# A change to a kernel

A Trainium2 kernel in raw Bass. Each change is traced through the code before it is run; then its result is given, and at the end why.

## The inputs

From the reference program:

~~~python
kernel_name = 'mk_gnn_preln_d4_gnn_r32_75fcd3'
~~~

The reference program's inputs, by name, type and shape:

~~~text
x: float32 [3125, 128]
src: int32 [100000]
dst: int32 [100000]
edge_type_16: int32 [100000]
edge_weight: float32 [100000]
L0_gnn_beta: float32 [1]
L0_gnn_eps: float32 [1]
L1_gnn_W1: float32 [128, 128]
L1_gnn_att_src1: float32 [4, 32]
L1_gnn_att_dst1: float32 [4, 32]
L1_gnn_b1: float32 [128]
L1_gnn_W2: float32 [128, 128]
L1_gnn_att_src2: float32 [4, 32]
L1_gnn_att_dst2: float32 [4, 32]
L1_gnn_b2: float32 [128]
L2_gnn_W: float32 [3, 128, 128]
L2_gnn_b: float32 [3, 128]
L2_gnn_gamma: float32 [3, 128]
L2_gnn_beta: float32 [3, 128]
L3_gnn_rel_weights: float32 [16, 128, 128]
L3_gnn_w_lin: float32 [128, 128]
L3_gnn_b_lin: float32 [128]
~~~

## The kernel

This version passes the check below. Parts that the changes do not touch are left out, as marked.

~~~python
from contextlib import ExitStack, contextmanager
import concourse.bass as bass
from concourse import mybir
FP32 = mybir.dt.float32
I32 = mybir.dt.int32
BF16 = mybir.dt.bfloat16
ALU = mybir.AluOpType
ACT = mybir.ActivationFunctionType
AX = mybir.AxisListType
P = 128
N_NODES, D = 3125, 128
N_EDGES = 100000
NT = -(-N_NODES // P)
NPAD = NT * P
LAST_ROWS = N_NODES - (NT - 1) * P
# ... lines 16 to 18 left out
CB = -(-NC_ // P)
# ... lines 20 to 29 left out
HEADS, HC = 4, 32
GROW3 = D + 4 * HEADS
N_RELS = 16
EPS = 1e-5
# ... lines 34 to 39 left out
SELECT = 20
# ... lines 41 to 44 left out
class Chain:
    def __init__(self, eng, sem, base=0):
        self.eng, self.sem, self.n, self.base = eng, sem, 0, base
    def __call__(self, ins):
        self.n += 1
        ins.then_inc(self.sem, 1)
        self.eng.wait_ge(self.sem, self.base + self.n)
# ... lines 52 to 60 left out
        def sb(name, shape, dt=FP32):
            return ctx.enter_context(nc.sbuf_tensor(f"{name}_{nc.next_id()}", shape, dt))
        def ps(name, shape, dt=FP32):
            return ctx.enter_context(nc.psum_tensor(f"{name}_{nc.next_id()}", shape, dt))
        def sem(name, for_pool_dma=False):
            s = nc.alloc_semaphore(f"{name}_{nc.next_id()}")
            if not for_pool_dma:
                sems.append(s)
            return s
        yield sb, ps, sem, (lambda: ctx.enter_context(nc.Block()))
def bc(ap, n):
    return ap.unsqueeze(len(ap.shape)).to_broadcast([*ap.shape, n])
def mid(ap, n):
    return ap.unsqueeze(1).to_broadcast([ap.shape[0], n, ap.shape[1]])
def at(i, n=1):
    return bass.ds(i, n)
def setup(nc, a, m):
    with phase(nc) as (sb, ps, sem, block_):
# ... lines 79 to 98 left out
        psum = ps("tp", [P, 2, 4, P])
        made, loaded, ends_in, cleared = sem("made"), sem("loaded"), sem("ends_in"), sem("cleared")
        keyed, spread = sem("keyed"), sem("spread")
# ... lines 102 to 105 left out
        stored, local, turned, taken, d_, b_in = sem("stored"), sem("local"), sem("turned"), sem("taken"), sem("d"), sem("b_in")
        block = block_()
# ... lines 108 to 110 left out
        def _(pool):
            kw = dict(allow_small_or_imprecise_dtypes=True)
# ... lines 113 to 132 left out
            for name, tile in (("src", raw[0]), ("dst", raw[1]), ("edge_type_16", raw[2]), ("edge_weight", w_raw)):
# ... lines 134 to 198 left out
        def _(pe):
            pe.wait_ge(local, 1)
            for b in range(CB):
                if b >= 2:
                    pe.wait_ge(taken, b - 1)
                for k in range(4):
                    last = nc.tensor.transpose(psum[:, b % 2, k, :], rec_pair[:, b, k * P:(k + 1) * P], m.ident[:, :])
                last.then_inc(turned, 1)
HEAD = 64
def cells(nc, m):
    with phase(nc) as (sb, ps, sem, block_):
# ... lines 210 to 212 left out
        ones, ones_b = sb("ones", [P, P]), sb("ones_b", [P, 1], BF16)
        of_tile = sb("of_tile", [P, CB, NT], BF16)
        tile_of = sb("tile_of", [P, NPP])
        before = sb("before", [P, CB * (CB + 1) // 2, P], BF16)
# ... lines 217 to 221 left out
        end, end_i = sb("end", [NT, NT]), sb("end_i", [NT, NT], I32)
        spread_base = sb("spread_base", [NT, NT, NT])
        first = sb("first", [P, CB, NT])
        row = [r.rearrange("p t f -> p (t f)")[0:1, 0:P * NT] for r in (m.acc[:, :, :], m.acc2[:, :, :])]
# ... lines 226 to 237 left out
        total, var, sq = sb("total", [P, NT]), sb("var", [P, NT]), sb("sq", [P, 2, D])
        centred, measured, bent = sem("centred"), sem("measured"), sem("bent")
        placed, var_ready, root, n2, root2, scattered = sem("placed"), sem("var_ready"), sem("root"), sem("n2"), sem("root2"), sem("scattered", True)
        empty = sb("empty", [P, NCH * 3 // 4])[:, :]
        psum = ps("rank", [P, 8, 512])
        tiles_in, numbered, split, totalled, counted, sized, summed, based, spread, offs, taken, ranked, select, d_ = (
# ... lines 244 to 250 left out
        block = block_()
        groups = [range(j, min(j + SELECT, P * b + P)) for b in range(CB) for j in range(P * b, P * b + P, SELECT)]
        per_block = -(-P // SELECT)
        @block.gpsimd
        def _(pool):
            nc.gpsimd.iota(kcol[:, :], [[P, KB]], 0, 1, allow_small_or_imprecise_dtypes=True)
            nc.gpsimd.iota(nowhere[:, :], [[0, CB], [P, P]], NOWHERE, 1, allow_small_or_imprecise_dtypes=True).then_inc(numbered, 1)
            nc.gpsimd.memset(empty, 1000.0).then_inc(filled, 1)
            pool.wait_ge(filled, 1)
            nc.gpsimd.memset(empty.rearrange("p (k c) -> p k c", c=3)[:, :, 2], 0.0).then_inc(blank, 1)
            pool.wait_ge(blanked, 64)
            pool.wait_ge(placed, 1)
            for j in range(HEAD):
                pool.indirect_dma_start(m.cells_dram[:, :], bass.IndirectOffsetOnAxis(ap=m.place[:, j:j + 1], axis=0), m.rec[:, j, :], None).then_inc(scattered, 16)
            pool.wait_ge(scattered, 16 * HEAD)
# ... lines 266 to 419 left out
        def _(pe):
# ... lines 421 to 438 left out
            flat = spread_base[:, :, :].rearrange("p a b -> p (a b)")
# ... lines 440 to 455 left out
    for gi, js in enumerate(SORTED):
# ... lines 457 to 465 left out
def source_tops(nc, m):
    RANGES = [(0, (KB - 1) * P), ((KB - 1) * P, NCH)]
    with phase(nc) as (sb, ps, sem, block_):
# ... lines 469 to 471 left out
        ev, rest, back = sb("ev", [P, P]), sb("rest", [P, P]), sb("back", [P, P])
# ... lines 473 to 481 left out
        psum = ps("alike", [P, 3, 8, P])
        tp = ps("tp", [P, 2, 512])
        moved = [sem(f"moved{g}", True) for g in range(R)]
        landed, made, tables_in, until_ready, until_out, until_in, rows_in0, rows_in1, prepped, stored, coded, code_turned = (
            sem(n) for n in ("landed", "made", "tables_in", "until_ready", "until_out", "until_in", "rows_in0", "rows_in1", "prepped", "stored", "coded", "code_turned"))
        rows_in, part_in = [rows_in0, rows_in1], [sem("part_in0"), sem("part_in1")]
        tiles_in, turned, copied, laid, peaked, seg_ready, seg_turned, seg_laid, spread, d_ = (
            sem(n) for n in ("tiles_in", "turned", "copied", "laid", "peaked", "seg_ready", "seg_turned", "seg_laid", "spread", "d"))
        block = block_()
        per_part = PART // 8
        @block.gpsimd
        def _(pool):
            nc.gpsimd.iota(shifts[:, :, :], [[1, BITS], [0, P]], 0, 0).then_inc(made, 1)
            sort_edges(nc, m, pool, moved, landed)
# ... lines 496 to 529 left out
        def _(dve):
# ... lines 531 to 585 left out
            flat = psum[:, :, :, :].rearrange("p r u e -> p (r u e)")
            split3(dve, step, v, flat[:, 0:NCH], [m.top_parts[:, :, k] for k in range(3)], all_rest[:, :], all_back[:, :])
        @block.scalar
        def _(act):
            for b in range(KB):
                act.wait_ge(turned, b + 1)
                cols = slice(b * P, (b + 1) * P)
                nc.scalar.activation(m.ends_col[:, :, cols], tp[:, b % 2, 0:2 * P].rearrange("p (c e) -> p c e", c=2), ACT.Copy)
                nc.scalar.activation(m.w_col[:, cols], tp[:, b % 2, 2 * P:3 * P], ACT.Copy).then_inc(copied, 1)
        @block.tensor
        def _(pe):
# ... lines 597 to 620 left out
            flat = psum[:, :, :, :].rearrange("p r u e -> p (r u e)")
# ... lines 622 to 625 left out
def edge_shares(nc, m):
    n_parts = NCH // PART
    with phase(nc) as (sb, ps, sem, block_):
# ... lines 629 to 631 left out
        psum = ps("tops", [P, 4, 512])
        row_in = [sem(f"row_in{k}") for k in range(3)]
        laid, told, summed, lowered, shared = (sem(n) for n in ("laid", "told", "summed", "lowered", "shared"))
        block = block_()
        @block.sync
        def _(sp):
            for q in range(n_parts):
                if q >= 3:
                    sp.wait_ge(laid, 4 * (q - 2))
                sp.dma_start(lo_row[q % 3][:, :], m.lo_dram[q * PART * P:(q + 1) * PART * P].rearrange("(o k) -> o k", o=1)
                             .to_broadcast([P, PART * P])).then_inc(row_in[q % 3], 16)
# ... lines 643 to 666 left out
        def _(act):
            for q in range(n_parts):
                act.wait_ge(lowered, q + 1)
                nc.scalar.activation(m.share_col[:, q * PART:(q + 1) * PART], gap[:, q % 2, :], ACT.Exp).then_inc(shared, 1)
        @block.tensor
        def _(pe):
            for q in range(n_parts):
                if q >= 4:
                    pe.wait_ge(summed, q - 3)
                for u in range(PART):
                    if u % 8 == 0:
                        pe.wait_ge(laid, 4 * q + u // 8 + 1)
                    last = nc.tensor.matmul(psum[:, q % 4, 3 * u:3 * u + 3], hot[q % 2][:, u * P:(u + 1) * P], m.top_parts[:, q * PART + u, :],
                                            start=True, stop=True)
                last.then_inc(told, 1)
TURNS = NCH // BB
RING = 3
STAGES = 4
HALVES = [range(c, min(c + 2, NCELLS)) for c in range(0, NCELLS, 2)]
def dense(nc, m):
    WIDTH = PLANES * P
    with phase(nc) as (sb, ps, sem, block_):
# ... lines 689 to 691 left out
        zeros_b, zeroed = sb("zeros_b", [P, 512], BF16), sem("zeroed")
        total = ps("total", [P, 8 * 512])
        spots = total[:, :].rearrange("p (s n) -> p s n", n=512)
        cleared, marked, summed, evicted, freed = (sem(n) for n in ("cleared", "marked", "summed", "evicted", "freed"))
        stored = [sem(f"stored{k}") for k in range(STAGES)]
        block = block_()
        @block.sync
        def _(sp):
            for i, cs in enumerate(HALVES):
                sp.wait_ge(evicted, i + 1)
                for c in cs:
                    d, t = c // NT, c % NT
                    sp.dma_start(m.ac_dram[t][:, :, d * P:(d + 1) * P], stage[:, i % STAGES, c % 2, :, :]).then_inc(stored[i % STAGES], 16)
            for k in range(STAGES):
                sp.wait_ge(stored[k], 16 * sum(len(cs) for cs in HALVES[k::STAGES]))
        @block.scalar
        def _(act):
# ... lines 709 to 711 left out
            end = end_of(0)
            for i, cs in enumerate(HALVES):
# ... lines 714 to 723 left out
                if i + 1 < len(HALVES) - 1:
                    end = end_of(i + 1)
# ... lines 726 to 733 left out
        def _(dve):
            v = nc.vector
            def mark(n):
# ... lines 737 to 739 left out
                v.tensor_tensor(to[:, b, :, 1, :], mid(m.iota[:, :], BB), bc(m.ends_col[:, 1, cols], P), ALU.is_equal).then_inc(marked, 1)
                v.tensor_tensor(from_[:, b, :, :], mid(m.iota[:, :], BB), bc(m.ends_col[:, 0, cols], P), ALU.is_equal).then_inc(marked, 1)
                dve.wait_ge(marked, 4 * n + 1)
                v.tensor_tensor(to[:, b, :, 0, :], to[:, b, :, 1, :], bc(m.w_col[:, cols], P), ALU.mult).then_inc(marked, 1)
                v.tensor_tensor(to[:, b, :, 2, :], to[:, b, :, 1, :], bc(m.share_col[:, cols], P), ALU.mult).then_inc(marked, 1)
            v.memset(fresh[:, :, :, :], 0.0).then_inc(cleared, 1)
            v.memset(zeros_b[:, :], 0.0).then_inc(cleared, 1)
            dve.wait_ge(cleared, 2)
            v.tensor_copy(fresh[:, 2, 1, :], m.ident[:, :])
            dve.wait_ge(zeroed, 1)
            v.tensor_copy(total[:, P:2 * P], m.ident[:, :]).then_inc(cleared, 1)
            v.sem_inc(freed, SPOTS)
            dve.wait_ge(cleared, 3)
# ... lines 753 to 755 left out
        def _(pe):
# ... lines 757 to 760 left out
            pe.wait_ge(cleared, 2)
# ... lines 762 to 764 left out
            pe.wait_ge(cleared, 3)
            word = word_of(0)
            need = need_of(word)
            for k in range(NCH // G):
# ... lines 769 to 773 left out
                for c in range(G):
                    u = (k * G + c) % BB
                    spot = pe.snap((word >> (3 * c)) & (SPOTS - 1), min_val=0, max_val=SPOTS - 1)
                    nc.tensor.matmul(spots[:, at(spot), 0:WIDTH].rearrange("p o n -> p (o n)"), from_[:, n % RING, u, :],
                                     to[:, n % RING, u, :, :].rearrange("p k d -> p (k d)"), start=False, stop=False, skip_group_check=True).then_inc(summed, 1)
# ... lines 779 to 785 left out
def l0_sum(nc, m):
    with phase(nc) as (sb, ps, sem, block_):
# ... lines 788 to 790 left out
        total = ps("total", [P, 8 * 512])
        strip_in = [sem(f"strip_in{k}") for k in range(L0_STRIPS)]
        d_, row_ready, used, closed, taken, flipped, based = (sem(n) for n in ("d", "row_ready", "used", "closed", "taken", "flipped", "based"))
        block = block_()
        blocks = [slice(k * 512, min(k * 512 + 512, NPAD)) for k in range(7)]
        groups = [range(t, min(t + 4, NT)) for t in range(0, NT, 4)]
        @block.sync
        def _(sp):
            for t in range(NT):
                if t >= L0_STRIPS:
                    sp.wait_ge(used, t - L0_STRIPS + 1)
                sp.dma_start(strip[:, t % L0_STRIPS, :], m.ac_dram[t][:, 2, :]).then_inc(strip_in[t % L0_STRIPS], 16)
        @block.vector
        def _(dve):
            v = nc.vector
            step = Chain(dve, d_)
            for t in range(NT):
                one = slice(t, t + 1)
                dve.wait_ge(strip_in[t % L0_STRIPS], 16 * (t // L0_STRIPS + 1))
                step(v.tensor_reduce(den[:, one], strip[:, t % L0_STRIPS, :], AX.X, ALU.add))
                step(v.scalar_tensor_tensor(den[:, one], den[:, one], 0.5, m.norm[:, one], ALU.max, ALU.mult))
                step(v.reciprocal(per_den[:, one], den[:, one]))
# ... lines 813 to 815 left out
            for g, tiles in enumerate(groups):
                dve.wait_ge(flipped, g + 1)
                cols = slice(g * 512, g * 512 + len(tiles) * P)
                into = m.x[:, tiles[0]:tiles[0] + len(tiles), :]
                step(v.tensor_tensor(into, into, total[:, cols].rearrange("p (t f) -> p t f", f=D), ALU.add))
        @block.scalar
        def _(act):
            for k, cols in enumerate(blocks):
                act.wait_ge(closed, k + 1)
                nc.scalar.activation(sums[:, cols], total[:, cols], ACT.Copy).then_inc(taken, 1)
        @block.tensor
        def _(pe):
            for t in range(NT):
                pe.wait_ge(row_ready, t + 1)
                for cols in blocks:
                    last = nc.tensor.matmul(total[:, cols], rows[:, t, :], strip[:, t % L0_STRIPS, cols], start=t == 0, stop=t == NT - 1)
                    if t == NT - 1:
                        last.then_inc(closed, 1)
                if t < NT - 1:
                    last.then_inc(used, 1)
            for g, tiles in enumerate(groups):
                pe.wait_ge(taken, g + 1)
# ... lines 838 to 881 stand in the diff
            for q, js in enumerate(groups):
                if q >= AHEAD:
                    pool.wait_ge(summed, q - AHEAD + 1)
# ... lines 885 to 911 stand in the diff
                pe.wait_ge(hot, gi + 1)
                for k, j in enumerate(js):
# ... lines 914 to 922 stand in the diff
        step(v.tensor_copy(part, rest))
# ... lines 924 to 972 stand in the diff
PIECE = HALF // 4
FLOOR = 3e38
def gat_layer(nc, m, weight, att_src, att_dst, bias, first):
    blocks = [slice(k * 512, min(k * 512 + 512, NPAD)) for k in range(7)]
    acc, acc2, h = (r.rearrange("p t f -> p (t f)") for r in (m.acc[:, :, :], m.acc2[:, :, :], m.h[:, :, :]))
    with phase(nc) as (sb0, ps0, sem0, block0):
        hw = sb0("hw", [P, NT, HEADS, 2 * HC])
        a_src, a_dst, b_row = sb0("a_src", [P, 2, NT, HEADS]), sb0("a_dst", [P, NT, HEADS]), sb0("b_row", [P, D])
        top = sb0("top", [P, NT, HEADS])
        att_rep = sb0("att_rep", [P, 3, HEADS, P])
        hwT = sb0("hwT", [P, NPAD])
        with phase(nc) as (sb, ps, sem, block_):
            w, att = sb("w", [P, D]), sb("att", [P, 2])
            low, high, att_h = sb("low", [P, HEADS]), sb("high", [P, HEADS]), sb("att_h", [P, 2, HEADS])
            psum = ps("proj", [P, 8, 512])
            w_in, att_in, d_, ready, done, taken, scored, noted, projected, laid = (
                sem(n) for n in ("w_in", "att_in", "d", "ready", "done", "taken", "scored", "noted", "projected", "laid"))
            block = block_()
            @block.sync
            def _(sp):
                sp.dma_start(w[:, :], weight).then_inc(w_in, 16)
                with nc.allow_non_contiguous_dma(reason="a number a partition"):
                    for k, v in enumerate((att_src, att_dst)):
                        sp.dma_start(att[:, k:k + 1], v.rearrange("h c -> (h c)").unsqueeze(1)).then_inc(att_in, 16)
                    sp.dma_start(b_row[:, :], row_of(bias)).then_inc(att_in, 16)
            @block.vector
            def _(dve):
                v = nc.vector
                step = Chain(dve, d_)
# ... lines 1002 to 1011 left out
                v.nop().then_inc(ready, 1)
                for t in range(NT):
                    dve.wait_ge(projected, t + 1)
                    v.tensor_copy(hw[:, t, :, 0:HC], psum[:, 2 + t % 4, 0:D].rearrange("p (h c) -> p h c", h=HEADS)).then_inc(laid, 1)
# ... lines 1016 to 1020 left out
            def _(act):
                for k, cols in enumerate(blocks):
                    act.wait_ge(done, k + 1)
                    nc.scalar.activation(hwT[:, cols], psum[:, k % 2, 0:cols.stop - cols.start], ACT.Copy).then_inc(taken, 1)
            @block.tensor
            def _(pe):
                pe.wait_ge(w_in, 16)
                for k, cols in enumerate(blocks):
                    if k >= 2:
                        pe.wait_ge(taken, k - 1)
                    nc.tensor.matmul(psum[:, k % 2, 0:cols.stop - cols.start], w[:, :], m.hT[:, cols], start=True, stop=True).then_inc(done, 1)
                for t in range(NT):
                    if t >= 4:
                        pe.wait_ge(laid, t - 3)
                    nc.tensor.matmul(psum[:, 2 + t % 4, 0:D], m.hT[:, t * P:(t + 1) * P], w[:, :], start=True, stop=True).then_inc(projected, 1)
                pe.wait_ge(taken, len(blocks))
                pe.wait_ge(ready, 1)
# ... lines 1038 to 1041 left out
        with phase(nc) as (sb, ps, sem, block_):
            row = sb("row", [P, HEADS, NPAD])
# ... lines 1044 to 1046 left out
            ones = sb("ones", [P, 1])
# ... lines 1048 to 1051 left out
            spread, taken, topped, masked = sem("spread"), sem("taken"), sem("topped"), sem("masked")
            mask_in, col_in, out = ([sem(f"{n}{k}") for k in range(2)] for n in ("mask_in", "col_in", "out"))
            ready, marked, turned, counted = (sem(n) for n in ("ready", "marked", "turned", "counted"))
            d_ = sem("d")
# ... lines 1056 to 1059 left out
            kind, into = (1, m.cnt) if first else (0, m.deg)
# ... lines 1061 to 1156 left out
BLOCKS = -(-HALF // P)
def gat_sums(nc, m, hw, a_src, b_row, top, att_rep, hwT):
# ... lines 1159 to 1161 left out
    acc, acc2, h_ = (r.rearrange("p t f -> p (t f)") for r in (m.acc[:, :, :], m.acc2[:, :, :], m.h[:, :, :]))
    with phase(nc) as (sb, ps, sem, block_):
        steep, flat = sb("steep", [P, 2, 2, HALF]), sb("flat", [P, 2, 2, HALF])
        count = sb("count", [P, 2, HALF])
        minus, diag = sb("minus", [P, P]), sb("diag", [P, BLOCKS, P])
        shared = sb("shared", [P, BLOCKS, P])
        both = shared[:, :, :].rearrange("p b n -> p (b n)")
# ... lines 1169 to 1174 left out
        psum = ps("sums", [P, 8, 512])
        peaked, exped, weighed, used = (sem(n) for n in ("peaked", "exped", "weighed", "used"))
        diag_made, lifted, laid = (sem(n) for n in ("diag_made", "lifted", "laid"))
        kept, across, shared_out, scaled, biased, split, curved, back, put = (
            sem(n) for n in ("kept", "across", "shared_out", "scaled", "biased", "split", "curved", "back", "put"))
        count_in = [sem(f"count_in{k}") for k in range(2)]
        block = block_()
# ... lines 1182 to 1193 left out
        def _(sp):
            for n in range(len(parts) * NT):
                h = parts[n // NT][0]
                if n >= 2:
                    sp.wait_ge(weighed, 2 * (n - 1))
                sp.dma_start(count[:, n % 2, :], m.ac_dram[n % NT][:, 1, h * HALF:(h + 1) * HALF]).then_inc(count_in[n % 2], 16)
        @block.scalar
        def _(act):
            def lay(j, r):
# ... lines 1203 to 1206 left out
                for q in (2 * pair, 2 * pair + 1):
                    into = (flat, steep)[kind][:, j % 2, kk, pieces[q]]
# ... lines 1209 to 1250 left out
        def _(dve):
            v = nc.vector
            def turn(j, kk):
                h, g = parts[j]
                tiles = slice(h * HALF // P, h * HALF // P + BLOCKS)
# ... lines 1256 to 1268 left out
            def scale(i):
                dve.wait_ge(shared_out, i + 1)
                v.tensor_tensor(by_block(y), across_view(i)[:, :, :, 0:HC], bc(share[:, :, :], HC), ALU.mult).then_inc(scaled, 1)
            def shift(i):
# ... lines 1273 to 1275 left out
                v.tensor_tensor(y2, y2, mid(b_row[:, g * 2 * HC:(g + 1) * 2 * HC], BLOCKS), ALU.add).then_inc(biased, 1)
# ... lines 1277 to 1315 left out
        def _(pe):
            def lift(j, r):
# ... lines 1318 to 1320 left out
                if r >= 2:
                    pe.wait_ge(laid, 16 * j + 2 * (r - 1))
# ... lines 1323 to 1331 left out
                last.then_inc(lifted, 1)
            def cross(i, bs):
                pe.wait_ge(kept, 4 * (i + 1))
                for b in bs:
                    w = min(P, HALF - b * P)
                    last = nc.tensor.transpose(psum[0:w, banks(i) + b // 4, b % 4 * P:(b % 4 + 1) * P], saved[:, b * P:b * P + w], m.ident[:, :])
                if bs[-1] == BLOCKS - 1:
                    last.then_inc(across, 1)
            def go_back(i, bs):
                pe.wait_ge(curved, i + 1)
                for b in bs:
                    w = min(P, HALF - b * P)
                    last = nc.tensor.transpose(psum[0:2 * HC, banks(i) + b // 4, b % 4 * P:b % 4 * P + w], y[0:w, b * 2 * HC:(b + 1) * 2 * HC], m.ident[0:w, 0:w])
                if bs[-1] == BLOCKS - 1:
                    last.then_inc(back, 1)
            for r in range(8):
                lift(0, r)
            for n in range(last_unit):
# ... lines 1350 to 1352 left out
                for q, piece in enumerate(pieces):
# ... lines 1354 to 1361 left out
                        cross(i - 1, range(9, BLOCKS))
                    if u == 17:
                        go_back(i - 1, range(0, 5))
                    if u == 18:
                        go_back(i - 1, range(5, 9))
                    if u == 19:
                        go_back(i - 1, range(9, BLOCKS))
                if i + 1 < len(parts) and 24 <= u < 40 and u % 2 == 0:
                    lift(i + 1, (u - 24) // 2)
# ... lines 1371 to 1418 stand in the diff
        w, xl = sb("w", [P, D]), sb("xl", [P, NT, D])
        strip = sb("strip", [P, STRIPS, NPAD])
        par = sb("par", [P, 3])
        pieces = [(s, min(s + 512, N_NODES)) for s in range(0, N_NODES, 512)]
        stats, mv = sb("stats", [P, len(pieces), 6]), sb("mv", [P, 2])
        scale, shift = sb("scale", [P, 1]), sb("shift", [P, 1])
        total = ps("total", [P, 8 * 512])
        w_in, p_in, done, taken, used, d_, var_ready, root = (
            sem(n) for n in ("w_in", "p_in", "done", "taken", "used", "d", "var_ready", "root"))
        strip_in = [sem(f"strip_in{k}") for k in range(STRIPS)]
        block = block_()
        blocks = [slice(k * 512, min(k * 512 + 512, N_NODES)) for k in range(7)]
        hT, lastT = m.hT[:, 0:N_NODES], m.lastT[:, 0:N_NODES]
        @block.sync
        def _(sp):
            sp.dma_start(w[:, :], weight).then_inc(w_in, 16)
            with nc.allow_non_contiguous_dma(reason="a number a partition"):
                for k, v in enumerate((b, gamma, beta)):
                    sp.dma_start(par[:, k:k + 1], v.unsqueeze(1)).then_inc(p_in, 16)
            for t in range(NT):
                if t >= STRIPS:
                    sp.wait_ge(used, t - STRIPS + 1)
                sp.dma_start(strip[:, t % STRIPS, :], m.ac_dram[t][:, 0, :]).then_inc(strip_in[t % STRIPS], 16)
        @block.tensor
        def _(pe):
            pe.wait_ge(w_in, 16)
            for t in range(NT):
                if t >= 4:
                    pe.wait_ge(taken, t - 3)
                nc.tensor.matmul(total[:, t % 4 * 512:t % 4 * 512 + D], m.hT[:, t * P:(t + 1) * P], w[:, :], start=True, stop=True).then_inc(done, 1)
            pe.wait_ge(taken, NT)
            for t in range(NT):
                pe.wait_ge(strip_in[t % STRIPS], 16 * (t // STRIPS + 1))
                into = strip[:, t % STRIPS, :]
                for cols in blocks:
                    last = nc.tensor.matmul(total[:, cols], xl[:, t, :], into[:, cols], start=t == 0, stop=t == NT - 1)
                last.then_inc(used, 1)
        @block.scalar
        def _(act):
            for t in range(NT):
                act.wait_ge(done, t + 1)
                nc.scalar.activation(xl[:, t, :], total[:, t % 4 * 512:t % 4 * 512 + D], ACT.Copy, scale=m.dinv[:, t:t + 1]).then_inc(taken, 1)
            act.wait_ge(var_ready, 1)
            nc.scalar.activation(scale[:, :], scale[:, :], ACT.Sqrt).then_inc(root, 1)
        @block.vector
        def _(dve):
# ... lines 1465 to 1476 left out
            v.tensor_scalar(scale[:, :], mv[:, 1:2], EPS, None, ALU.add).then_inc(var_ready, 1)
            dve.wait_ge(root, 1)
            step(v.reciprocal(scale[:, :], scale[:, :]))
            step(v.tensor_tensor(scale[:, :], scale[:, :], par[:, 1:2], ALU.mult))
            step(v.tensor_scalar(hT, lastT, mv[:, 0:1], scale[:, 0:1], ALU.subtract, ALU.mult))
            step(v.tensor_scalar(hT, hT, par[:, 2:3], 0.0, ALU.add, ALU.max))
def rgcn_table(nc, m, rel_weights):
    with phase(nc) as (sb, ps, sem, block_):
        w = sb("w", [P, N_RELS, D])
        rows = sb("rows", [P, 2, N_RELS, D])
        psum = ps("rel", [P, 2, 4, 512])
        w_in, done, taken = sem("w_in"), sem("done"), sem("taken")
        out = [sem("out0"), sem("out1")]
        block = block_()
        table = m.rel_dram.rearrange("(r t p) f -> t p r f", r=N_RELS, p=P)
        @block.sync
        def _(sp):
            sp.dma_start(w[:, :, :], rel_weights.rearrange("r i h -> i r h")).then_inc(w_in, 16)
            for t in range(NT):
                sp.wait_ge(taken, 4 * (t + 1))
                sp.dma_start(table[t], rows[:, t % 2, :, :]).then_inc(out[t % 2], 16)
            for k in range(2):
                sp.wait_ge(out[k], 16 * ((NT + 1 - k) // 2))
        @block.tensor
        def _(pe):
            pe.wait_ge(w_in, 16)
            for t in range(NT):
                for g in range(4):
                    if t >= 2:
                        pe.wait_ge(taken, 4 * (t - 2) + g + 1)
                    nc.tensor.matmul(psum[:, t % 2, g, :], m.hT[:, t * P:(t + 1) * P],
                                     w[:, 4 * g:4 * g + 4, :].rearrange("p r f -> p (r f)"), start=True, stop=True).then_inc(done, 1)
        @block.scalar
        def _(act):
            for t in range(NT):
                if t >= 2:
                    act.wait_ge(out[t % 2], 16 * (t // 2))
                for g in range(4):
# ... lines 1515 to 1546 stand in the diff
    m = Memory()
    with ExitStack() as ctx:
        def sb(name, shape, dt=FP32):
            return ctx.enter_context(nc.sbuf_tensor(name, shape, dt))
        m.iota, m.ident = sb("iota", [P, P]), sb("ident", [P, P])
        m.pcol = sb("pcol", [P, 1])
        m.beta, m.eps1 = sb("beta", [P, 1]), sb("eps1", [P, 1])
        m.x, m.h = sb("x", [P, NT, D]), sb("h", [P, NT, D])
        m.acc, m.acc2 = sb("acc", [P, NT, D]), sb("acc2", [P, NT, GROW3])
        m.dinv, m.cnt_inv, m.deg, m.cnt = (sb(n, [P, NT]) for n in ("dinv", "cnt_inv", "deg", "cnt"))
# ... lines 1557 to 1563 left out
        m.rel_dram = dram("rel_dram", [N_RELS * NPAD, D])
        m.first_dram, m.cell_dram = dram("first_dram", [NPP, NT]), dram("cell_dram", [4, NCH])
        m.cells_dram, m.ends_dram = dram("cells_dram", [P * NCH + P * P, 3]), dram("ends_dram", [NCELLS], I32)
        m.ac_dram = dram("ac_dram", [NT, P, PLANES, NPAD])
        m.mask_dram = dram("mask_dram", [NT, P, NPAD], BF16)
        m.tile_dram = dram("tile_dram", [NPP], I32)
        with ExitStack() as tables:
# ... lines 1571 to 1573 left out
            early_acc, early_acc2 = (r.rearrange("p t f -> p (t f)")[:, 0:2 * NCH].rearrange("p (k c) -> p k c", k=2) for r in (m.acc[:, :, :], m.acc2[:, :, :]))
# ... lines 1575 to 1580 left out
                setup(nc, a, m)
                m.rec, m.place = sb0("rec", [P, NPAIRS_PAD, 3]), sb0("place", [P, NPAIRS_PAD], I32)
                cells(nc, m)
                source_tops(nc, m)
            edge_shares(nc, m)
            dense(nc, m)
            l0_sum(nc, m)
        m.hT = sb("hT", [P, NPAD])
        if stop > 1:
# ... lines 1590 to 1618 stand in the diff
def kernel(**inputs):
    import numpy as _np
    import concourse.bacc as _bacc
    from concourse import mybir as _mybir
    from concourse.bass_utils import run_bass_kernel_spmd as _run
    nc = _bacc.Bacc("TRN2", target_bir_lowering=False, num_devices=1)
    arrays, args = {}, {}
    for name in _INS:
        v = _np.ascontiguousarray(inputs[name])
# ... lines 1628 to 1633 left out
~~~

## The check

Each version is built for the chip and then run in the instruction-level simulator with its race detector on. The run must end, and the outputs must be finite and agree with the reference within bounds. A version can fail by a data race, a semaphore race, a deadlock, NaN or inf, wrong values, a read of memory that it has not written, or a refusal by the build. The simulator fills memory that was never written with NaN and refuses most reads of bytes that still belong to an earlier tile.

## Change 1, to the kernel above

~~~diff
--- before.py
+++ after.py
@@ -838,44 +838,113 @@
                 for k, t in enumerate(tiles):
                     last = nc.tensor.transpose(total[:, g * 512 + k * P:g * 512 + (k + 1) * P], sums[:, t * P:(t + 1) * P], m.ident[:, :])
                 last.then_inc(flipped, 1)
-def layernorm_relu(nc, m, out):
+def norm_turn(nc, m, add, along):
+    groups = [range(t, min(t + 4, NT)) for t in range(0, NT, 4)]
+    columns = [slice(b * 512, min(b * 512 + 512, NPAD)) for b in range(7)]
     with phase(nc) as (sb, ps, sem, block_):
-        total, var = sb("total", [P, NT]), sb("var", [P, NT])
-        sq = sb("sq", [P, NT, D])
-        d_, var_ready, root = sem("d"), sem("var_ready"), sem("root")
+        stats, mv, rstd = sb("stats", [P, NT, 6]), sb("mv", [P, NT, 2]), sb("rstd", [P, NT])
+        came, went = ps("came", [P, 2, 4, P]), ps("went", [P, 2, 4, P])
+        back, added, measured, told, var_ready, root, normed, flipped, taken, d_ = (
+            sem(n) for n in ("back", "added", "measured", "told", "var_ready", "root", "normed", "flipped", "taken", "d"))
+        if along:
+            diag, ones = sb("diag", [P, NT, P]), sb("ones", [P, P])
+            pos, safe = sb("pos", [P, NT]), sb("safe", [P, NT])
+            row = ps("row", [P, 2, 512])
+            lifted, degree_root, spread, laid, row_taken = (sem(n) for n in ("lifted", "degree_root", "spread", "laid", "row_taken"))
         block = block_()
+        hT = m.hT[:, :].rearrange("p (t n) -> p t n", t=NT)
+        @block.tensor
+        def _(pe):
+            if add:
+                for g, tiles in enumerate(groups):
+                    if g >= 2:
+                        pe.wait_ge(added, g - 1)
+                    for k, t in enumerate(tiles):
+                        last = nc.tensor.transpose(came[:, g % 2, k, :], hT[:, t, :], m.ident[:, :])
+                    last.then_inc(back, 1)
+            if along:
+                pe.wait_ge(spread, 1)
+                flat = diag[:, :, :].rearrange("p t d -> p (t d)")
+                for b, cols in enumerate(columns):
+                    if b >= 2:
+                        pe.wait_ge(row_taken, b - 1)
+                    nc.tensor.matmul(row[:, b % 2, 0:cols.stop - cols.start], ones[:, :], flat[:, cols], start=True, stop=True).then_inc(laid, 1)
+            for g, tiles in enumerate(groups):
+                pe.wait_ge(normed, tiles[-1] + 1)
+                if g >= 2:
+                    pe.wait_ge(taken, g - 1)
+                for k, t in enumerate(tiles):
+                    last = nc.tensor.transpose(went[:, g % 2, k, :], m.h[:, t, :], m.ident[:, :])
+                last.then_inc(flipped, 1)
+        @block.scalar
+        def _(act):
+            if along:
+                act.wait_ge(lifted, 1)
+                nc.scalar.activation(safe[:, :], safe[:, :], ACT.Sqrt).then_inc(degree_root, 1)
+            act.wait_ge(var_ready, 1)
+            nc.scalar.activation(rstd[:, :], rstd[:, :], ACT.Sqrt).then_inc(root, 1)
+            if along:
+                for b, cols in enumerate(columns):
+                    act.wait_ge(laid, b + 1)
+                    nc.scalar.activation(m.dinv_row[:, cols], row[:, b % 2, 0:cols.stop - cols.start], ACT.Copy).then_inc(row_taken, 1)
+            for g, tiles in enumerate(groups):
+                act.wait_ge(flipped, g + 1)
+                n = len(tiles)
+                nc.scalar.activation(hT[:, tiles[0]:tiles[0] + n, :], went[:, g % 2, 0:n, :], ACT.Relu).then_inc(taken, 1)
         @block.vector
         def _(dve):
             v = nc.vector
             step = Chain(dve, d_)
-            step(v.tensor_reduce(total[:, :], m.x[:, :, :], AX.X, ALU.add))
-            step(v.tensor_scalar(total[:, :], total[:, :], 1.0 / D, None, ALU.mult))
-            step(v.tensor_tensor(out[:, :, 0:D], m.x[:, :, :], bc(total[:, :], D), ALU.subtract))
-            step(v.tensor_tensor(sq[:, :, :], out[:, :, 0:D], out[:, :, 0:D], ALU.mult))
-            step(v.tensor_reduce(var[:, :], sq[:, :, :], AX.X, ALU.add))
-            v.tensor_scalar(var[:, :], var[:, :], 1.0 / D, EPS, ALU.mult, ALU.add).then_inc(var_ready, 1)
+            if along:
+                v.memset(ones[:, :], 1.0)
+                step(v.tensor_scalar(m.cnt_inv[:, :], m.cnt[:, :], 1.0, None, ALU.max))
+                step(v.reciprocal(m.cnt_inv[:, :], m.cnt_inv[:, :]))
+                step(v.tensor_scalar(pos[:, :], m.deg[:, :], 0.0, None, ALU.is_gt))
+                step(v.tensor_tensor(safe[:, :], m.deg[:, :], pos[:, :], ALU.mult))
+                step(v.tensor_tensor(safe[:, :], safe[:, :], pos[:, :], ALU.subtract))
+                v.tensor_scalar(safe[:, :], safe[:, :], 1.0, None, ALU.add).then_inc(lifted, 1)
+            for g, tiles in enumerate(groups):
+                if add:
+                    n = len(tiles)
+                    into = m.x[:, tiles[0]:tiles[0] + n, :]
+                    dve.wait_ge(back, g + 1)
+                    v.tensor_tensor(into, into, came[:, g % 2, 0:n, :], ALU.add).then_inc(added, 1)
+                    dve.wait_ge(added, g + 1)
+                for t in tiles:
+                    v.bn_stats(stats[:, t, :], m.x[:, t, :]).then_inc(measured, 1)
+            dve.wait_ge(measured, NT)
+            for t in range(NT):
+                v.bn_aggr(mv[:, t, :], stats[:, t, :]).then_inc(told, 1)
+            dve.wait_ge(told, NT)
+            v.tensor_scalar(rstd[:, :], mv[:, :, 1], EPS, None, ALU.add).then_inc(var_ready, 1)
+            if along:
+                dve.wait_ge(degree_root, 1)
+                step(v.reciprocal(safe[:, :], safe[:, :]))
+                step(v.tensor_tensor(m.dinv[:, :], safe[:, :], pos[:, :], ALU.mult))
+                v.tensor_tensor(diag[:, :, :], mid(m.ident[:, :], NT), bc(m.dinv[:, :], P), ALU.mult).then_inc(spread, 1)
             dve.wait_ge(root, 1)
-            step(v.reciprocal(var[:, :], var[:, :]))
-            step(v.tensor_tensor(out[:, :, 0:D], out[:, :, 0:D], bc(var[:, :], D), ALU.mult))
-            step(v.tensor_scalar(out[:, :, 0:D], out[:, :, 0:D], 0.0, None, ALU.max))
-        @block.scalar
-        def _(act):
-            act.wait_ge(var_ready, 1)
-            nc.scalar.activation(var[:, :], var[:, :], ACT.Sqrt).then_inc(root, 1)
+            step(v.reciprocal(rstd[:, :], rstd[:, :]))
+            for t in range(NT):
+                v.tensor_scalar(m.h[:, t, :], m.x[:, t, :], mv[:, t, 0:1], rstd[:, t:t + 1], ALU.subtract, ALU.mult).then_inc(normed, 1)
 def tile_times(pe, word, k, scale):
     down = P.bit_length() - scale.bit_length()
     return pe.snap((word >> (5 * k + down)) & (31 * scale), min_val=0, max_val=31 * scale)
 AHEAD = 16
 SLOTS = AHEAD * G
-def relation_sum(nc, m):
+def relation_sum(nc, m, weight, b_lin, out_dram):
     groups = [range(j, min(j + G, NPAIRS)) for j in range(0, NPAIRS, G)]
+    quads = [range(t, min(t + 4, NT)) for t in range(0, NT, 4)]
     with phase(nc) as (sb, ps, sem, block_):
         ring = sb("ring", [P, SLOTS, D])
         onehot = sb("onehot", [P, U, P])
-        zeros = sb("zeros", [P, 512])
+        zeros_b = sb("zeros_b", [P, 512], BF16)
+        w, b_row = sb("w", [P, D]), sb("b_row", [P, D])
         total = ps("total", [P, 8 * 512])
+        proj = total[:, 7 * 512:].rearrange("p (k f) -> p k f", f=D)
         fetched = [sem(f"fetched{k}", True) for k in range(AHEAD)]
         cleared, hot, summed, closed, d_ = (sem(n) for n in ("cleared", "hot", "summed", "closed", "d"))
+        w_in, projected, proj_out, ready, tanhed, final, stored = (
+            sem(n) for n in ("w_in", "projected", "proj_out", "ready", "tanhed", "final", "stored"))
         block = block_()
         @block.gpsimd
         def _(pool):
@@ -885,27 +954,69 @@
                 for j in js:
                     pool.indirect_dma_start(ring[:, j % SLOTS, :], None, m.rel_dram[:, :],
                                             bass.IndirectOffsetOnAxis(ap=m.rel_pair[:, j:j + 1], axis=0)).then_inc(fetched[q % AHEAD], 16)
+        @block.sync
+        def _(sp):
+            sp.dma_start(w[:, :], weight).then_inc(w_in, 16)
+            sp.dma_start(b_row[:, :], row_of(b_lin)).then_inc(w_in, 16)
+            for b, tiles in enumerate(quads):
+                sp.wait_ge(final, b + 1)
+                if tiles[-1] < NT - 1:
+                    sp.dma_start(out_dram[tiles[0] * P:(tiles[-1] + 1) * P, :].rearrange("(t p) f -> p t f", p=P),
+                                 m.x[:, tiles[0]:tiles[-1] + 1, :]).then_inc(stored, 16)
+                else:
+                    sp.dma_start(out_dram[(NT - 1) * P:, :], m.x[0:LAST_ROWS, NT - 1, :]).then_inc(stored, 16)
+            sp.wait_ge(stored, 16 * len(quads))
+        @block.scalar
+        def _(act):
+            for b, tiles in enumerate(quads):
+                act.wait_ge(projected, b + 1)
+                nc.scalar.activation(m.acc2[:, tiles[0]:tiles[-1] + 1, 0:D], proj[:, 0:len(tiles), :], ACT.Copy).then_inc(proj_out, 1)
+            for b, tiles in enumerate(quads):
+                act.wait_ge(ready, b + 1)
+                some = m.acc[:, tiles[0]:tiles[-1] + 1, 0:D]
+                nc.scalar.activation(some, some, ACT.Tanh).then_inc(tanhed, 1)
         @block.vector
         def _(dve):
             v = nc.vector
-            v.memset(zeros[:, :], 0.0).then_inc(cleared, 1)
+            step = Chain(dve, d_)
+            v.memset(zeros_b[:, :], 0.0).then_inc(cleared, 1)
             for gi, js in enumerate(groups):
                 if gi >= R:
                     dve.wait_ge(summed, gi - R + 1)
                 for j in js:
                     last = v.tensor_scalar(onehot[:, j % U, :], m.iota[:, :], m.loc_pair[:, j:j + 1], None, ALU.is_equal)
                 last.then_inc(hot, 1)
-            step = Chain(dve, d_)
+                if gi == 2 * AHEAD:
+                    dve.wait_ge(w_in, 32)
+                    dve.wait_ge(proj_out, len(quads))
+                    step(v.tensor_tensor(m.acc2[:, :, 0:D], m.acc2[:, :, 0:D], mid(b_row[:, :], NT), ALU.add))
             dve.wait_ge(closed, 1)
-            for b in range(7):
-                tiles = slice(4 * b, min(4 * b + 4, NT))
-                n = min(4 * b + 4, NT) - 4 * b
-                step(v.tensor_copy(m.acc[:, tiles, 0:D], total[:, b * 512:b * 512 + n * D].rearrange("p (t f) -> p t f", f=D)))
+            def add_up(b):
+                tiles, n = quads[b], len(quads[b])
+                some, cols = slice(tiles[0], tiles[0] + n), slice(b * 512, b * 512 + n * D)
+                step(v.tensor_tensor(m.acc[:, some, 0:D], total[:, cols].rearrange("p (t f) -> p t f", f=D), bc(m.cnt_inv[:, some], D), ALU.mult))
+                v.tensor_tensor(m.acc[:, some, 0:D], m.acc[:, some, 0:D], m.acc2[:, some, 0:D], ALU.add).then_inc(ready, 1)
+            def end(b):
+                some = slice(quads[b][0], quads[b][-1] + 1)
+                dve.wait_ge(tanhed, b + 1)
+                v.tensor_tensor(m.x[:, some, :], m.x[:, some, :], m.acc[:, some, 0:D], ALU.add).then_inc(final, 1)
+            for b in range(len(quads)):
+                add_up(b)
+                if b >= 1:
+                    end(b - 1)
+            end(len(quads) - 1)
         @block.tensor
         def _(pe):
             pe.wait_ge(cleared, 1)
             for b in range(7):
-                nc.tensor.matmul(total[:, b * 512:(b + 1) * 512], zeros[:, 0:P], zeros[:, :], start=True, stop=False)
+                nc.tensor.matmul(total[:, b * 512:(b + 1) * 512], zeros_b[:, 0:P], zeros_b[:, :], start=True, stop=False, skip_group_check=True)
+            pe.wait_ge(w_in, 32)
+            for b, tiles in enumerate(quads):
+                if b >= 1:
+                    pe.wait_ge(proj_out, b)
+                for k, t in enumerate(tiles):
+                    last = nc.tensor.matmul(proj[:, k, :], m.hT[:, t * P:(t + 1) * P], w[:, :], start=True, stop=True)
+                last.then_inc(projected, 1)
             for gi, js in enumerate(groups):
                 word = pe.value_load(m.word_row[0:1, gi + 1:gi + 2])
                 pe.wait_ge(fetched[gi % AHEAD], 16 * (G * (gi // AHEAD) + len(js)))
@@ -914,9 +1025,8 @@
                     col = tile_times(pe, word, k, D)
                     last = nc.tensor.matmul(total[:, at(col, D)], onehot[:, j % U, :], ring[:, j % SLOTS, :], start=False, stop=False, skip_group_check=True)
                 last.then_inc(summed, 1)
-            for b in range(7):
-                last = nc.tensor.matmul(total[:, b * 512:(b + 1) * 512], zeros[:, 0:P], zeros[:, :], start=False, stop=True)
-            last.then_inc(closed, 1)
+            pe.wait_ge(summed, len(groups))
+            pe.nop(nofuse=True).then_inc(closed, 1)
 def split3(dve, step, v, x, parts, rest, back):
     step(v.tensor_copy(rest, x))
     for k, part in enumerate(parts):
@@ -924,49 +1034,6 @@
         step(v.tensor_copy(back, part))
         if k < 2:
             step(v.tensor_tensor(rest, rest, back, ALU.subtract))
-def flip_nodes(nc, m, src, dst):
-    with phase(nc) as (sb, ps, sem, block_):
-        psum = ps("flip", [P, 2, 4, P])
-        flipped, taken = sem("flipped"), sem("taken")
-        block = block_()
-        groups = [range(t, min(t + 4, NT)) for t in range(0, NT, 4)]
-        @block.tensor
-        def _(pe):
-            for g, tiles in enumerate(groups):
-                if g >= 2:
-                    pe.wait_ge(taken, g - 1)
-                for k, t in enumerate(tiles):
-                    last = nc.tensor.transpose(psum[:, g % 2, k, :], src[:, t, 0:D], m.ident[:, :])
-                last.then_inc(flipped, 1)
-        @block.scalar
-        def _(act):
-            for g, tiles in enumerate(groups):
-                act.wait_ge(flipped, g + 1)
-                n = len(tiles)
-                nc.scalar.activation(dst[:, tiles[0] * P:(tiles[0] + n) * P].rearrange("p (k e) -> p k e", k=n),
-                                     psum[:, g % 2, 0:n, :], ACT.Copy).then_inc(taken, 1)
-def project(nc, m, weight, out, scale=None):
-    with phase(nc) as (sb, ps, sem, block_):
-        w = sb("w", [P, D])
-        psum = ps("proj", [P, 4, 512])
-        w_in, done, taken = sem("w_in"), sem("done"), sem("taken")
-        block = block_()
-        @block.sync
-        def _(sp):
-            sp.dma_start(w[:, :], weight).then_inc(w_in, 16)
-        @block.tensor
-        def _(pe):
-            pe.wait_ge(w_in, 16)
-            for t in range(NT):
-                if t >= 4:
-                    pe.wait_ge(taken, t - 3)
-                nc.tensor.matmul(psum[:, t % 4, 0:D], m.hT[:, t * P:(t + 1) * P], w[:, :], start=True, stop=True).then_inc(done, 1)
-        @block.scalar
-        def _(act):
-            for t in range(NT):
-                act.wait_ge(done, t + 1)
-                kw = {} if scale is None else {"scale": scale[:, t:t + 1]}
-                nc.scalar.activation(out[:, t, 0:D], psum[:, t % 4, 0:D], ACT.Copy, **kw).then_inc(taken, 1)
 def row_of(v):
     return v.unsqueeze(0).to_broadcast([P, v.shape[0]])
 HALF = -(-N_NODES // 64) * 32
@@ -1371,48 +1438,6 @@
             i = len(parts) - 1
             cross(i, range(BLOCKS))
             go_back(i, range(BLOCKS))
-def add_to_x(nc, m, src):
-    with phase(nc) as (sb, ps, sem, block_):
-        block = block_()
-        @block.vector
-        def _(dve):
-            nc.vector.tensor_tensor(m.x[:, :, :], m.x[:, :, :], src, ALU.add)
-def dinv_along(nc, m):
-    with phase(nc) as (sb, ps, sem, block_):
-        diag, ones = sb("diag", [P, NT, P]), sb("ones", [P, P])
-        psum = ps("along", [P, 7 * 512])
-        pos, safe = sb("pos", [P, NT]), sb("safe", [P, NT])
-        d_, ready, done, lifted, root = sem("d"), sem("ready"), sem("done"), sem("lifted"), sem("root")
-        block = block_()
-        @block.vector
-        def _(dve):
-            v = nc.vector
-            step = Chain(dve, d_)
-            v.memset(ones[:, :], 1.0)
-            step(v.tensor_scalar(m.cnt_inv[:, :], m.cnt[:, :], 1.0, None, ALU.max))
-            step(v.reciprocal(m.cnt_inv[:, :], m.cnt_inv[:, :]))
-            step(v.tensor_scalar(pos[:, :], m.deg[:, :], 0.0, None, ALU.is_gt))
-            step(v.tensor_tensor(safe[:, :], m.deg[:, :], pos[:, :], ALU.mult))
-            step(v.tensor_tensor(safe[:, :], safe[:, :], pos[:, :], ALU.subtract))
-            v.tensor_scalar(safe[:, :], safe[:, :], 1.0, None, ALU.add).then_inc(lifted, 1)
-            dve.wait_ge(root, 1)
-            step(v.reciprocal(safe[:, :], safe[:, :]))
-            step(v.tensor_tensor(m.dinv[:, :], safe[:, :], pos[:, :], ALU.mult))
-            v.tensor_tensor(diag[:, :, :], mid(m.ident[:, :], NT), bc(m.dinv[:, :], P), ALU.mult).then_inc(ready, 1)
-            dve.wait_ge(done, 1)
-            v.tensor_copy(m.dinv_row[:, :], psum[:, 0:NPAD])
-        @block.scalar
-        def _(act):
-            act.wait_ge(lifted, 1)
-            nc.scalar.activation(safe[:, :], safe[:, :], ACT.Sqrt).then_inc(root, 1)
-        @block.tensor
-        def _(pe):
-            pe.wait_ge(ready, 1)
-            flat = diag[:, :, :].rearrange("p t d -> p (t d)")
-            for b in range(7):
-                cols = slice(b * 512, min(b * 512 + 512, NPAD))
-                last = nc.tensor.matmul(psum[:, cols], ones[:, :], flat[:, cols], start=True, stop=True)
-            last.then_inc(done, 1)
 STRIPS = 5
 def gcn_layer(nc, m, l, weight, b, gamma, beta):
     with phase(nc) as (sb, ps, sem, block_):
@@ -1515,32 +1540,6 @@
                     act.wait_ge(done, 4 * t + g + 1)
                     nc.scalar.activation(rows[:, t % 2, 4 * g:4 * g + 4, :].rearrange("p r f -> p (r f)"),
                                          psum[:, t % 2, g, :], ACT.Copy).then_inc(taken, 1)
-def rgcn_finish(nc, m, b_lin, out_dram):
-    with phase(nc) as (sb, ps, sem, block_):
-        b_row = sb("b_row", [P, D])
-        b_in, d_, ready, tanhed, final, out = (sem(n) for n in ("b_in", "d", "ready", "tanhed", "final", "out"))
-        block = block_()
-        @block.sync
-        def _(sp):
-            sp.dma_start(b_row[:, :], row_of(b_lin)).then_inc(b_in, 16)
-            sp.wait_ge(final, 1)
-            sp.dma_start(out_dram[0:(NT - 1) * P, :].rearrange("(t p) f -> p t f", p=P), m.x[:, 0:NT - 1, :]).then_inc(out, 16)
-            sp.dma_start(out_dram[(NT - 1) * P:, :], m.x[0:LAST_ROWS, NT - 1, :]).then_inc(out, 16)
-            sp.wait_ge(out, 32)
-        @block.vector
-        def _(dve):
-            v = nc.vector
-            step = Chain(dve, d_)
-            step(v.tensor_tensor(m.acc[:, :, 0:D], m.acc[:, :, 0:D], bc(m.cnt_inv[:, :], D), ALU.mult))
-            step(v.tensor_tensor(m.acc[:, :, 0:D], m.acc[:, :, 0:D], m.acc2[:, :, 0:D], ALU.add))
-            dve.wait_ge(b_in, 16)
-            v.tensor_tensor(m.acc[:, :, 0:D], m.acc[:, :, 0:D], mid(b_row[:, :], NT), ALU.add).then_inc(ready, 1)
-            dve.wait_ge(tanhed, 1)
-            v.tensor_tensor(m.x[:, :, :], m.x[:, :, :], m.acc[:, :, 0:D], ALU.add).then_inc(final, 1)
-        @block.scalar
-        def _(act):
-            act.wait_ge(ready, 1)
-            nc.scalar.activation(m.acc[:, :, 0:D], m.acc[:, :, 0:D], ACT.Tanh).then_inc(tanhed, 1)
 class Memory:
     pass
 def gnn_kernel(nc, a, out_dram, stop=99):
@@ -1590,29 +1589,19 @@
             with ExitStack() as middle:
                 def sb1(name, shape):
                     return middle.enter_context(nc.sbuf_tensor(name, shape, FP32))
-                layernorm_relu(nc, m, m.h)
-                flip_nodes(nc, m, m.h, m.hT)
+                norm_turn(nc, m, False, False)
                 gat_layer(nc, m, a["L1_gnn_W1"], a["L1_gnn_att_src1"], a["L1_gnn_att_dst1"], a["L1_gnn_b1"], True)
                 gat_layer(nc, m, a["L1_gnn_W2"], a["L1_gnn_att_src2"], a["L1_gnn_att_dst2"], a["L1_gnn_b2"], False)
-                flip_nodes(nc, m, m.hT[:, :].rearrange("p (t n) -> p t n", t=NT), m.h[:, :, :].rearrange("p t f -> p (t f)"))
-                add_to_x(nc, m, m.h[:, :, :])
         if stop > 2:
             with ExitStack() as late:
                 m.lastT = late.enter_context(nc.sbuf_tensor("lastT", [P, NPAD], FP32))
                 m.dinv_row = late.enter_context(nc.sbuf_tensor("dinv_row", [P, NPAD], FP32))
-                dinv_along(nc, m)
-                layernorm_relu(nc, m, m.h)
-                flip_nodes(nc, m, m.h, m.hT)
+                norm_turn(nc, m, True, True)
                 for l in range(3):
                     gcn_layer(nc, m, l, a["L2_gnn_W"][l], a["L2_gnn_b"][l], a["L2_gnn_gamma"][l], a["L2_gnn_beta"][l])
-                flip_nodes(nc, m, m.hT[:, :].rearrange("p (t n) -> p t n", t=NT), m.h[:, :, :].rearrange("p t f -> p (t f)"))
-                add_to_x(nc, m, m.h[:, :, :])
-        layernorm_relu(nc, m, m.h)
-        flip_nodes(nc, m, m.h, m.hT)
+        norm_turn(nc, m, True, False)
         rgcn_table(nc, m, a["L3_gnn_rel_weights"])
-        project(nc, m, a["L3_gnn_w_lin"], m.acc2)
-        relation_sum(nc, m)
-        rgcn_finish(nc, m, a["L3_gnn_b_lin"], out_dram)
+        relation_sum(nc, m, a["L3_gnn_w_lin"], a["L3_gnn_b_lin"], out_dram)
 _INS = ['x', 'src', 'dst', 'edge_type_16', 'edge_weight', 'L0_gnn_beta', 'L0_gnn_eps', 'L1_gnn_W1', 'L1_gnn_att_src1',
         'L1_gnn_att_dst1', 'L1_gnn_b1', 'L1_gnn_W2', 'L1_gnn_att_src2', 'L1_gnn_att_dst2', 'L1_gnn_b2', 'L2_gnn_W',
         'L2_gnn_b', 'L2_gnn_gamma', 'L2_gnn_beta', 'L3_gnn_rel_weights', 'L3_gnn_w_lin', 'L3_gnn_b_lin']
~~~

### Trace

1. Hunks in order.
- H1: `layernorm_relu` becomes `norm_turn`. SBUF `stats`, `mv`, `rstd`, `diag`, `ones`, `pos`, `safe`; PSUM `came`, `went`, `row`; semaphores `back` to `row_taken`; touches `m.x`, `m.h`, `m.hT`, `m.dinv`, `m.dinv_row`, `m.cnt_inv`. `relation_sum` gains `zeros_b` (bf16), `w`, `b_row`, `proj` = bank 7 of `total`, and seven semaphores.
- H2: sync block loads `w`, `b_row` and stores by quads; scalar block copies `proj` and applies Tanh; the vector block adds the bias at `gi == 2 * AHEAD`, then `add_up`/`end`; the PE zeroes with `skip_group_check=True` and runs the projection.
- H3: the closing zero matmuls become `wait_ge(summed, ...)` plus `nop`.
- H4: `flip_nodes` and `project` removed.
- H5: `add_to_x` and `dinv_along` removed.
- H6: `rgcn_finish` removed.
- H7: call sites.

2. Shapes. NT = 25, NPAD = 3200, LAST_ROWS = 53. There are 7 groups, the last being tile 24 alone. `came` is 2×4×128 fp32 = 4096 B, two banks with one per slot; `went` and `row` are the same. Six of eight banks are used. `total` banks 0 to 6 hold 3200 columns, so bank 7 is free for `proj`.

3. `came`. PE trip g=2 waits `added >= 1`, raised by the add that read slot 0; g=6 waits `added >= 5`, the reader of slot 0 at g=4. The DVE waits `back >= g+1`, then `added >= g+1` before `bn_stats` reads `m.x`. Ordered both ways.

4. Does the Relu into `hT` overwrite what the `came` transposes read? The Relu waits `flipped`, carried by later transposes, and matmuls complete in program order (the Trainium skill, "PSUM — Partial Sum Buffer"). Also `normed` follows `measured >= 25`, which follows `added >= 7`, which follows `back >= 7`. No overwrite is early.

5. Statistics. `bn_aggr` follows `measured >= NT`, and `rstd` follows `told >= NT`. `mv[:, :, 1]` is taken as variance, as `mv[:, 1:2]` is in `gcn_layer`. Each `bn_stats` covers 128 elements into 6 values. Both pointer scalars are fp32. Relu after the transpose equals Relu before it. Padding rows of tile 24 get variance plus EPS, as in the removed code. `went` trip g=6 waits `normed >= 25` and `taken >= 5`.

6. Cycle with `along`? ACT order is `lifted`, `var_ready`, `laid`, `flipped`. The DVE raises `lifted` first, `var_ready` after needing only `back`, then waits `degree_root` (available) and raises `spread`. It waits `root`, which ACT raises before its `laid` loop. The PE runs `came`, `row`, `went`. `row` b=2 waits `row_taken >= 1`, which ACT gives after `root`. No cycle forms. `v.memset(ones...)` carries no increment; it precedes stepped instructions and `spread` on the in-order DVE queue, the same lines as in the removed `dinv_along`.

7. Dropped writes. The removed flips left the layer output in `m.h`. It is now added directly from `came`, and `m.h` is rewritten before `went` reads it. `m.h` now holds values before Relu. `gat_layer` aliases `h`, and its uses are left out. `gcn_layer` lines 1465 to 1476 are left out too.

8. `proj` handshake. PE b=1 waits `proj_out >= 1`; ACT waits `projected >= b+1`. Four `start=True` matmuls share bank 7: each clears that bank's bits only and overwrites its own columns, and nothing accumulates there, so the data stay. Bits in banks 0 to 6 remain set by the zero matmuls. During the last ACT read of bank 7 the PE writes `total[:, at(col, D)]`. The declared bound is 31×128 = 3968, which reaches bank 7, but real tiles are at most 24, column 3072, bank 6. The writer of `word_row` is left out.

9. `w_in`. Two DMAs share it, and both waiters ask for 32, the full count. No partial value is used.

10. Bias add at gi = 32. It waits `w_in >= 32` and `proj_out >= 7`, neither of which depends on the DVE after `cleared`. NPAIRS and G are left out, so whether gi reaches 32 is not printed; `HEAD = 64` and 100000 edges suggest many groups.

11. H3. `pe.wait_ge(summed, len(groups))` makes the PE wait on increments attached to its matmuls, so the `nop` increment follows their completion. That avoids the trailing-nop hazard that the PSUM page of step 4 warns of. `closed` is sound as synchronisation.

12. Accumulation groups. The seven opening matmuls have `start=True, stop=False`, and no matmul with `stop=True` ever lands on banks 0 to 6. Is reading them legal? The Trainium skill, "PSUM — Partial Sum Buffer", says the last flag has no observable effect and that a synchronised read of a partial sum mid-group is allowed. The openers now carry `skip_group_check=True`, as the accumulating matmuls do, so none of the writers to these banks is checked. What the checker does on the later DVE read, the Trainium skill does not say. The bf16 zeros give exact fp32 zeros.

13. `add_up`. The first op is stepped, then the add raises `ready`. It takes one PSUM input, which is legal. ACT waits `ready >= b+1`; `end(b)` waits `tanhed >= b+1`; SP waits `final >= b+1`. The order is add_up(0), add_up(1), end(0), …, add_up(6), end(5), end(6), so `final` reaches 7 in quad order. Quads touch disjoint slices of `m.acc` and `m.x`. The DVE reads banks 0 to 6 after `closed`, and ACT no longer touches PSUM, since `proj_out >= 7` was awaited. `Chain(dve, d_)` counts 1 + 7 steps on a fresh semaphore.

14. Values. The old form was acc×cnt_inv + proj + bias; the new is acc×cnt_inv + (proj + bias). Only rounding differs. `m.cnt_inv` is written in `norm_turn(True, True)`, before this phase.

15. Stores. Quads 0 to 5 end at tile 23 < 24 and write rows 0 to 3071. Quad 6 writes rows 3072 to 3124 from 53 partitions. Seven DMAs give 112 = 16×7.

16. Does the projection overwrite live data in `m.acc2`? It was written by `project` just before `relation_sum` in the old order, so nothing in this phase could have used it otherwise. `m.hT` is still the output of `norm_turn`. SBUF in this phase changes by −1024 B + 1024 B; `norm_turn` holds about 14.5 KiB with `diag`, near the 12.5 KiB `sq` it replaces.

17. Weighing. No certain fault appears in the printed lines. The riskiest new access is the DVE read of `total` in `add_up` with groups never stopped; `pe.wait_ge(summed, len(groups))` orders it, and `skip_group_check=True` covers the writers. Next ranks the ACT read of bank 7 beside the register-addressed matmuls, apart as long as tile numbers stay at or below 24. The forecast is a pass, with those two as residual risks.

Verdict before the run: it passes the check (chance of passing: 66 in 100).

### Result

The version passed the check.

## Why change 1 passed

A near version failed with a data race:

~~~text
PsumBankConflict: PSUM bank conflict (core 0): Activation READ(total_48592) and the earlier PE WRITE(total_48592) both use PSUM bank 7, partitions 0-31, and nothing orders them: the earlier instruction is PE instruction #8712 and engine Activation is only synchronized with PE instructions through #8709.
Prior Instruction I-52374 :  PE Matmult out=[dt.float32@total_48592_set+3968:[[4096, 128], [1, 128]]] in=[dt.float32@w_48590_set:[[128, 128], [1, 128]], dt.float32@hT_set+384:[[3200, 128], [1, 128]]] start_tensor_calc=True stop_tensor_calc=True tile_size=(128, 128) tile_position=(0, 0)  update:S[projected_48615]++1
[cut]
~~~

From that version to this one:

~~~diff
--- before.py
+++ after.py
@@ -969,7 +969,7 @@
         @block.scalar
         def _(act):
-            for t in range(NT):
-                act.wait_ge(projected, t + 1)
-                nc.scalar.activation(m.acc2[:, t, 0:D], proj[:, t % 4, :], ACT.Copy).then_inc(proj_out, 1)
+            for b, tiles in enumerate(quads):
+                act.wait_ge(projected, b + 1)
+                nc.scalar.activation(m.acc2[:, tiles[0]:tiles[-1] + 1, 0:D], proj[:, 0:len(tiles), :], ACT.Copy).then_inc(proj_out, 1)
             for b, tiles in enumerate(quads):
                 act.wait_ge(ready, b + 1)
@@ -989,5 +989,5 @@
                 if gi == 2 * AHEAD:
                     dve.wait_ge(w_in, 32)
-                    dve.wait_ge(proj_out, NT)
+                    dve.wait_ge(proj_out, len(quads))
                     step(v.tensor_tensor(m.acc2[:, :, 0:D], m.acc2[:, :, 0:D], mid(b_row[:, :], NT), ALU.add))
             dve.wait_ge(closed, 1)
@@ -1012,8 +1012,10 @@
                 nc.tensor.matmul(total[:, b * 512:(b + 1) * 512], zeros_b[:, 0:P], zeros_b[:, :], start=True, stop=False, skip_group_check=True)
             pe.wait_ge(w_in, 32)
-            for t in range(NT):
-                if t >= 4:
-                    pe.wait_ge(proj_out, t - 3)
-                nc.tensor.matmul(proj[:, t % 4, :], m.hT[:, t * P:(t + 1) * P], w[:, :], start=True, stop=True).then_inc(projected, 1)
+            for b, tiles in enumerate(quads):
+                if b >= 1:
+                    pe.wait_ge(proj_out, b)
+                for k, t in enumerate(tiles):
+                    last = nc.tensor.matmul(proj[:, k, :], m.hT[:, t * P:(t + 1) * P], w[:, :], start=True, stop=True)
+                last.then_inc(projected, 1)
             for gi, js in enumerate(groups):
                 word = pe.value_load(m.word_row[0:1, gi + 1:gi + 2])
~~~

The tightest place is `proj`, which lies wholly in PSUM bank 7 (columns 3584 to 4095 of `total`). The Trainium skill, "PSUM — Partial Sum Buffer", gives the rule: two engines in one bank and quadrant at once collide, even on disjoint columns. The message agrees.

The near version treated the four slots of `proj` as a ring: `if t >= 4: pe.wait_ge(proj_out, t - 3)`. Tiles 1 to 3 were written with no wait, while `act.wait_ge(projected, t + 1)` released the first copy after tile 0. The message names the write at `+3968` (3584 + 3×128, slot 3) from `hT_set+384` (tile 3), PE instruction #8712, with Activation synchronized only through #8709, three earlier. The reader is likely the copy of tile 0.

This version hands over the whole bank. `last.then_inc(projected, 1)` sits on the quad's final matmul, and matmuls complete in program order, so `act.wait_ge(projected, b + 1)` covers the whole quad. `pe.wait_ge(proj_out, b)` holds quad b until the copy of quad b − 1 has finished.

The copy of quad 6 is not ordered against the matmuls into `total[:, at(col, D)]` of groups 0 to 32 (later groups wait for a `hot` that follows `dve.wait_ge(proj_out, len(quads))`). These stay out of bank 7 while tile numbers are at most 24 (column 3072, bank 6). No chip run is shown.

The trace in hindsight. The forecast was right. Step 8 decided it by quoting both `proj` waits, though it never stated the bank rule, and step 17 ranked the unstopped groups and the register-addressed matmuls as the risks instead. One number is off: step 16's "about 14.5 KiB" is 14,412 B, about 14.1 KiB.

Steps 7, 8 (`word_row`) and 10 rested on left-out lines. Step 12's "none of the writers to these banks is checked" guessed at the checker. Step 6 closed the `ones` memset partly on the removed code.

The pass settles, for the simulator only, that the unstopped groups can be read, that the bias add at `gi == 2 * AHEAD` is reached (provided that the bias, whose values are not printed, is not zero), and that no bank 7 conflict was reported.

To carry over. When several matmul outputs are packed into one PSUM bank that another engine drains, check that the handoff covers the whole bank in both directions: the reader waits for the last write into the bank, and the next write waits for the read. Per-slot waits over disjoint columns are not enough.
